# A change to a kernel

A Trainium2 kernel in Tile. Each change is traced through the code before it is run; then its result is given, and at the end why.

## The kernel

This version passes the check below. Parts that the changes do not touch are left out, as marked.

~~~python
from contextlib import ExitStack
import concourse.bass as bass
import concourse.tile as tile
from concourse import mybir
from concourse.bass import ds
from concourse.masks import make_identity, make_upper_triangular
from concourse._compat import with_exitstack
F32 = mybir.dt.float32
BF = mybir.dt.bfloat16
I32 = mybir.dt.int32
AF = mybir.ActivationFunctionType
OP = mybir.AluOpType
AX = mybir.AxisListType
P = 128
NEG = -1.0e30
G = 128
CG = 4
CE = CG * G
@with_exitstack
def kernel_body(ctx: ExitStack, tc: tile.TileContext, a, out):
    nc = tc.nc
    N, D = a["x"].shape
    NE = a["src"].shape[0]
    L = a["L0_gnn_t"].shape[0]
    D2 = 2 * D
    H = 8
    NT = (N + P - 1) // P
    NT2 = NT + NT % 2
    NP = NT * P
# ... lines 30 to 48 stand in the diff
    dram = ctx.enter_context(tc.tile_pool(name="dram", bufs=1, space=bass.MemoryType.DRAM))
    def ps(name, shape, bufs=1):
        return psum.tile(shape, F32, name=name, bufs=bufs)
    def ps_a(shape):
        return ps("z", shape, 3)
    src_s = dram.tile([NE], I32, name="src_s")
    dst_s = dram.tile([NE], I32, name="dst_s")
    ea_s = dram.tile([NE, D], F32, name="ea_s")
    order = dram.tile([NE, 4], I32, name="order")
# ... lines 58 to 64 stand in the diff
    keeps_d = dram.tile([2, HALF], BF, name="keeps_d")
    nc.scalar.preload_act_table_set("natural_log_exp_and_others")
    ident = const.tile([P, P], F32, name="ident")
    make_identity(nc, ident)
    identb = const.tile([P, P], BF, name="identb")
# ... lines 70 to 72 left out
    ones = const.tile([P, P], F32, name="ones")
    nc.vector.memset(ones, 1.0)
    upper = const.tile([P, P], F32, name="upper")
    make_upper_triangular(nc, upper, val=1.0, diag=True)
    iota_row = const.tile([P, P], F32, name="iota_row")
    nc.gpsimd.iota(iota_row, pattern=[[1, P]], base=0, channel_multiplier=0,
                   allow_small_or_imprecise_dtypes=True)
    iota_b = const.tile([P, P], BF, name="iota_b")
# ... lines 81 to 86 stand in the diff
    zero1 = const.tile([P, 1], F32, name="zero1")
    nc.vector.memset(zero1, 0.0)
    neg1 = const.tile([P, 1], F32, name="neg1")
    nc.vector.memset(neg1, NEG)
    empty = const.tile([1, D2 + D], F32, name="empty")
    for h in range(2):
        nc.vector.memset(empty[:, h * D:h * D + 32], 1.0)
        nc.vector.memset(empty[:, h * D + 32:(h + 1) * D], -EPS)
    nc.vector.memset(empty[:, D2:], 0.0)
    nc.sync.dma_start(st0[2 * HALF:2 * HALF + 1, :], empty[:, 0:D2])
    nc.sync.dma_start(st1[2 * HALF:2 * HALF + 1, :], empty[:, D2:])
    def load(name, shape, ap):
        t = const.tile(shape, F32, name=name)
        nc.sync.dma_start(t, ap)
        return t
# ... lines 102 to 107 left out
    XT = nodes.tile([P, NT2 * D], F32, name="XT")
    XIT = nodes.tile([P, NT2 * D], F32, name="XIT")
    XR = XIT.rearrange("p (i d) -> p i d", d=D)
# ... lines 111 to 113 left out
            nc.sync.dma_start(t[s * D:(s + 1) * D, :], v[:, None])
        return t
    def spread_row(name, v):
        return load(name, [P, v.shape[0]], v[None, :].to_broadcast([P, v.shape[0]]))
    encW = twice("encW", a["L0_gnn_encW"])
# ... lines 119 to 158 stand in the diff
        nc.vector.memset(over_half[s * D:(s + 1) * D, s * D:(s + 1) * D], 1.0 / D)
    tcol = load("tcol", [P, L], a["L0_gnn_t"][None, :].to_broadcast([P, L]))
    teps = const.tile([P, L], F32, name="teps")
    nc.vector.tensor_scalar_mul(teps, tcol, EPS)
    linW = twice("linW", a["L0_gnn_linW"])
# ... lines 164 to 166 left out
    DQ = D2 + D
    WKVQ = const.tile([P, 2, DQ], F32, name="WKVQ")
    nc.vector.memset(WKVQ, 0.0)
    bKVQ = const.tile([P, DQ], F32, name="bKVQ")
    for n, to in (("K", slice(0, D2, 2)), ("V", slice(1, D2, 2)), ("Q", slice(D2, DQ))):
        w = twice("W" + n, a["L1_gnn_W" + n])
        for s in range(2):
            nc.vector.tensor_copy(WKVQ[s * D:(s + 1) * D, s, to], w[s * D:(s + 1) * D, s * D:(s + 1) * D])
        nc.vector.tensor_copy(bKVQ[:, to], spread_row("b" + n, a["L1_gnn_b" + n]))
    heads = const.tile([P, P], F32, name="heads")
    nc.vector.tensor_reduce(
        heads[:, 0:P // H], ident.rearrange("p (h d) -> p h d", d=H), AX.X, OP.add)
    nc.vector.tensor_scalar_mul(heads[:, 0:P // H], heads[:, 0:P // H], INV_SQRT_D)
    head_sum = const.tile([P, P], F32, name="head_sum")
    nc.vector.tensor_copy(head_sum.rearrange("p (h d) -> p h d", d=H),
                          heads[:, 0:P // H, None].to_broadcast([P, P // H, H]))
    idxA = const.tile([P, R, KT], I32, name="idxA")
    idxB = const.tile([P, R, KT], I32, name="idxB")
# ... lines 185 to 189 left out
    begins = const.tile([P, NT], I32, name="begins")
    second = const.tile([P, 1], I32, name="second")
    amid = const.tile([P, NT], F32, name="amid")
# ... lines 193 to 197 left out
    def rows(v):
        return v.rearrange("(r w) -> r w", w=W)
    edge = None
# ... lines 201 to 221 left out
    def prepare(src, dst, falls=None):
        with tc.tile_pool(name="marks", bufs=1) as pool:
            prepare_marks(pool, dst, falls)
        with tc.tile_pool(name="cols", bufs=1) as pool:
            prepare_indices(pool, src, dst)
    def prepare_marks(pool, dst, falls):
        near = {}
        for name, sh in (("cur", 0), ("before", -1), ("after", 1)):
# ... lines 230 to 242 left out
            last = MX - 1 if sh > 0 else MX
# ... lines 244 to 278 left out
            pf = ps("dec", [1, 2])
# ... lines 280 to 339 left out
    def place_nodes(pool, cnt, tag):
# ... lines 341 to 350 left out
        before = pool.tile([P, NT], F32, name="nbefore")
        nc.vector.tensor_sub(before, upto, cnt)
        return upto, before
    def rows_of_nodes(pool, ph):
        def t(name):
            return pool.tile([P, NT], F32, name="rn_" + name, bufs=1)
        V = nc.vector
        cnt = t("cnt")
        V.tensor_copy(cnt, ph)
        upto, before = place_nodes(pool, cnt, "ept")
        some = t("some")
        V.tensor_scalar(some, cnt, 0.0, None, op0=OP.is_gt)
        ra, rb, inb = t("ra"), t("rb"), t("inb")
        V.tensor_scalar(inb, before, float(HALF), None, op0=OP.is_ge)
        V.tensor_scalar(ra, upto, float(HALF), 2.0, op0=OP.min, op1=OP.mult)
        V.tensor_scalar_add(ra, ra, -2.0)
        V.tensor_scalar(rb, before, -2.0, float(2 * NE - 1), op0=OP.mult, op1=OP.add)
        V.tensor_sub(rb, rb, ra)
        V.tensor_mul(rb, rb, inb)
        V.tensor_add(ra, ra, rb)
        V.tensor_scalar_add(ra, ra, float(-2 * HALF))
        V.tensor_mul(ra, ra, some)
        V.tensor_scalar_add(ends, ra, float(2 * HALF))
        ba, bb, spare = t("ba"), t("bb"), t("spare")
# ... lines 375 to 381 stand in the diff
        sec = t("sec")
        V.tensor_scalar(sec, bb, sp1, None, op0=OP.subtract)
        V.tensor_mul(sec, sec, amid)
        sec1 = pool.tile([P, 1], F32, name="rn_sec1")
        V.tensor_reduce(sec1, sec, AX.X, OP.add)
        V.tensor_add(second, sec1, sp1)
# ... lines 388 to 429 stand in the diff
        to_table(table, t[:, :n, :], i0, n)
# ... lines 431 to 451 stand in the diff
        unsorted = nc.values_load(flag[0:1, 0:1])
    def sort_edges():
        with tc.tile_pool(name="sort", bufs=1) as sp:
            lower = sp.tile([P, P], F32, name="lower")
            nc.vector.tensor_sub(lower, ones, upper)
            ph = ps("hist", [P, NT])
            for j in range(0, R * KT, 5):
                add_counts(*count(sp, ph, j, j + 5))
            cnt = sp.tile([P, NT], F32, name="cnt")
            nc.vector.tensor_copy(cnt, ph)
            _, free = place_nodes(sp, cnt, "ept")
            eid = sp.tile([P, KT], I32, name="eid")
            nc.gpsimd.iota(eid, pattern=[[P, KT]], base=0, channel_multiplier=1)
            with tc.For_i(0, R, 1) as r:
# ... lines 466 to 468 left out
                with nc.allow_non_contiguous_dma(reason="edges that come in no order"):
                    nc.sync.dma_start(s_c, a["src"][ds(r * W, W)].rearrange("(k p) -> p k", p=P))
                    nc.sync.dma_start(d_c, a["dst"][ds(r * W, W)].rearrange("(k p) -> p k", p=P))
# ... lines 472 to 475 left out
                nc.vector.tensor_scalar_add(eid, eid, float(W))
# ... lines 477 to 479 left out
                for k in range(KT):
# ... lines 481 to 490 left out
                    at = sp.tile([P, 2], F32, name="at", bufs=3)
                    nc.vector.scalar_tensor_tensor(scr, pt[:, 1, :], d_f[:, k:k + 1], lower,
                                                   op0=OP.is_equal, op1=OP.mult, accum_out=at[:, 0:1])
                    pg = ps("lg", [P, NT])
# ... lines 495 to 500 left out
                    ph = ps("dec", [P, NT])
                    nc.tensor.matmul(ph, ol, oh, start=True, stop=True)
                    nc.vector.tensor_add(free, free, ph)
                    nc.gpsimd.indirect_dma_start(
                        out=order, out_offset=bass.IndirectOffsetOnAxis(ap=pos[:, 0:1], axis=0),
                        in_=pay[:, k, :], in_offset=None)
            o_r = sp.tile([R, W, 4], I32, name="o_r")
            nc.sync.dma_start(o_r, order.rearrange("(r w) c -> r w c", w=W))
            for c, to in ((0, dst_s), (1, src_s)):
                o_c = sp.tile([R, W], I32, name="o_c", bufs=2)
                nc.vector.tensor_copy(o_c, o_r[:, :, c])
                nc.sync.dma_start(rows(to), o_c)
            with tc.For_i(0, R, 1) as r:
                pid = sp.tile([P, KT], I32, name="pid", bufs=2)
                with nc.allow_non_contiguous_dma(reason="edges that come in no order"):
                    nc.sync.dma_start(
                        pid, order[ds(r * W, W), 2:3].rearrange("(k p) c -> p (k c)", p=P))
                er = sp.tile([P, KT, D], F32, name="er", bufs=2)
                for k in range(KT):
                    nc.gpsimd.indirect_dma_start(
                        out=er[:, k, :], out_offset=None, in_=a["edge_attr_64"],
                        in_offset=bass.IndirectOffsetOnAxis(ap=pid[:, k:k + 1], axis=0))
                nc.sync.dma_start(ea_s[ds(r * W, W), :].rearrange("(k p) d -> p k d", p=P), er)
    zeros = const.tile([P, 512], F32, name="zeros")
    nc.vector.memset(zeros, 0.0)
    def gather(t, table, idx):
# ... lines 527 to 534 stand in the diff
        ea = edge.tile([P, CE], F32, name="ea", bufs=3)
        nc.sync.dma_start(ea[:, :n * G], eaT[:, cols])
        return ea
    def load_rows(k, ea_rows):
        g0, n, cols = span(k)
        er = edge.tile([P, 2, CG, D], F32, name="er", bufs=3)
        e1 = NE - g0 * G
        nc.sync.dma_start(er[:, 0, :n, :],
                          ea_rows[g0 * G:(g0 + n) * G, :].rearrange("(g p) d -> p g d", p=G))
        nc.sync.dma_start(er[:, 1, :n, :],
                          ea_rows[e1 - n * G:e1, :].rearrange("(g p) d -> p g d", p=G))
        return er
    def turn_rows(k, er):
        g0, n, cols = span(k)
        pt = ps("ept", [P, CE])
        for g in range(n):
            nc.tensor.matmul(pt[:D, g * G:(g + 1) * G], er[:, 0, g, :], ident, start=True, stop=True)
            nc.tensor.matmul(pt[D:, g * G:(g + 1) * G], er[:, 1, n - 1 - g, :], anti,
                             start=True, stop=True)
        ea = edge.tile([P, CE], F32, name="ea", bufs=3)
        nc.scalar.activation(ea[:, :n * G], pt[:, :n * G], AF.Copy)
        nc.sync.dma_start(eaT[:, cols], ea[:, :n * G])
        return ea
    class InOrder:
        def __init__(self):
            self.block, self.last = nc.cur_bb.bb, {}
            self.seen = len(self.block.instructions)
        def __call__(self):
            for ins in self.block.instructions[self.seen:]:
                before = self.last.get(ins.engine)
                if before is not None:
                    tc.add_manual_dep(
                        ins, before.name,
                        mybir.DependencyInfo(mybir.DependencyClass.NoSync, mybir.DependencyReason.DATA),
                        reason="order")
                self.last[ins.engine] = ins
            self.seen = len(self.block.instructions)
    def load_marks(k, rows):
        g0, n, cols = span(k)
# ... lines 574 to 577 left out
    V, S = nc.vector, nc.scalar
    def softmax_layer(l, ea_rows=None):
        prev = {}
        ph = ps("hist", [P, NT]) if ea_rows is not None else None
        per = 9
        if ph is not None:
            numbers = ps("oe", [P, P])
            V.tensor_copy(numbers, iota_row)
        def fetch(k):
            return load_marks(k, ends_d), load_ea(k) if ea_rows is None else load_rows(k, ea_rows)
        def front(k, marks, ea):
            g0, n, cols = span(k)
            m = n * G
            xg = edge.tile([P, CG, 2, D], F32, name="xg", bufs=7)
# ... lines 592 to 599 left out
            lg = ps("lg", [P, CE])
            S.activation(lg[:, :m], z[:, :m], AF.Relu)
            S.activation(lg[:, :m], lg[:, :m], AF.Identity, bias=teps[:, l:l + 1],
                         scale=tcol[:, l:l + 1])
            u = edge.tile([P, CE + 1], F32, name="u")
            last = prev.get("u", neg1)
# ... lines 606 to 609 left out
            up = edge.tile([P, CE], F32, name="up")
# ... lines 611 to 615 left out
        def decay(k, up):
            g0, n, cols = span(k)
            m = n * G
            dec = ps("dec", [P, CE])
# ... lines 620 to 626 left out
        def back(k, z, u, dec, e):
            g0, n, cols = span(k)
            m = n * G
            me = edge.tile([P, CE], F32, name="me", bufs=1)
            V.scalar_tensor_tensor(me[:, :m], z[:, :m], 0.0, e[:, :m], op0=OP.max, op1=OP.mult)
            se = edge.tile([P, CE], F32, name="se")
            V.tensor_tensor_scan(se[:, :m], dec[:, :m], e[:, :m], prev.get("e", zero1),
                                 op0=OP.mult, op1=OP.add)
            sm = edge.tile([P, CE], F32, name="sm")
            V.tensor_tensor_scan(sm[:, :m], dec[:, :m], me[:, :m], prev.get("m", zero1),
                                 op0=OP.mult, op1=OP.add)
            prev["e"], prev["m"] = se[:, m - 1:m], sm[:, m - 1:m]
            if k == NC - 1:
                fin = edge.tile([P, 3], F32, name="fin", bufs=1)
                V.tensor_copy(fin[:, 0:1], u[:, m:m + 1])
                V.tensor_copy(fin[:, 1:2], se[:, m - 1:m])
                V.tensor_copy(fin[:, 2:3], sm[:, m - 1:m])
                pb = ps("oe", [D, 3])
                nc.tensor.matmul(pb, ident[:, D:], fin, start=True, stop=True)
                far = edge.tile([D, 3], F32, name="far", bufs=1)
                V.tensor_copy(far, pb)
                top = edge.tile([D, 4], F32, name="top", bufs=1)
                V.tensor_add(top[:, 0:1], far[:, 0:1], bothneg[:D, :])
                V.tensor_max(top[:, 1:2], top[:, 0:1], fin[:D, 0:1])
                V.tensor_sub(top[:, 2:3], fin[:D, 0:1], top[:, 1:2])
                V.tensor_sub(top[:, 3:4], top[:, 0:1], top[:, 1:2])
                S.activation(top[:, 2:4], top[:, 2:4], AF.Exp)
                for i, t in ((1, se), (2, sm)):
# ... lines 655 to 661 stand in the diff
                "(b e s) (h x) -> s h e b x", e=32, s=2, h=2)
            for q in range(4):
                nc.sync.dma_start(rows_out[q // 2, q % 2],
                                  so[q * 32:(q + 1) * 32, :m // 32].rearrange("p b i c -> p b (i c)"))
        order = InOrder()
        got = [fetch(k) for k in range(2)]
        ea = got[0][1] if ea_rows is None else turn_rows(0, got[0][1])
        held, counts = None, []
        for k in range(NC):
            if k + 2 < NC:
                got.append(fetch(k + 2))
            z, u, up, e = front(k, got[k][0], ea)
            if k + 1 < NC:
                ea = got[k + 1][1] if ea_rows is None else turn_rows(k + 1, got[k + 1][1])
            for c in counts:
                add_counts(*c)
            if counts and counts[-1][-1] == R * KT:
                rows_of_nodes(edge, ph)
            if held is not None:
                back(k - 1, *held)
            held = z, u, decay(k, up), e
# ... lines 683 to 816 stand in the diff
        step = P * 512
        for f in range(0, 2 * HALF * D, step):
            w = min(step, 2 * HALF * D - f) // P
            nc.sync.dma_start(flat[f:f + w * P].rearrange("(p w) -> p w", p=P), zeros[:, :w])
    def attention_layer():
        prev = {}
        def fetch(k):
            g0, n, cols = span(k)
            q = edge.tile([P, CG, 2, D], F32, name="q", tag="er", bufs=3)
            nc.sync.dma_start(
                q[:, :n], qs[2 * g0 * G:2 * (g0 + n) * G, :].rearrange("(g p s) d -> p g s d", p=G, s=2))
            return load_marks(k, keeps_d), q, load_ea(k)
        def ahead(k, keep, q, ea):
            g0, n, cols = span(k)
            m = n * G
            pq = ps("oe", [P, CE])
            for g in range(n):
                nc.tensor.matmul(pq[:, g * G:(g + 1) * G], q[:, g, :, :].rearrange("p s d -> p (s d)"),
                                 ident, start=True, stop=True)
            pe = ps("hist", [P, CE])
            nc.tensor.matmul(pe[:, :m], WE, ea[:, :m], start=True, stop=True)
            qh = edge.tile([P, CE], F32, name="qh", tag="u")
            V.tensor_tensor_scan(qh[:, :m], keep[:, :m], pq[:, :m], prev.get("q", zero1),
                                 op0=OP.mult, op1=OP.add)
            prev["q"] = qh[:, m - 1:m]
            eq = edge.tile([P, CE], F32, name="eq", tag="sm")
            V.scalar_tensor_tensor(eq[:, :m], pe[:, :m], bE, qh[:, :m], op0=OP.add, op1=OP.mult)
            return eq
        def fetch_kv(k):
            g0, n, cols = span(k)
            kvs = []
            for g in range(n):
                if g % 2 == 0:
                    kvs.append(edge.tile([P, 2, 2, D2], F32, name="kv", tag="xg", bufs=7))
# ... lines 851 to 853 left out
        def scores(k, kvs, eq):
            g0, n, cols = span(k)
            m = n * G
            pk = ps_a([P, CE])
            pv = ps_a([P, CE])
            for pt, d0 in ((pk, 0), (pv, 1)):
                for g in range(n):
                    nc.tensor.matmul(pt[:, g * G:(g + 1) * G],
# ... lines 862 to 864 left out
            psc = ps("dec", [P, CE])
            nc.tensor.matmul(psc[:, :m], head_sum, eq[:, :m], start=True, stop=True)
            return pv, psc
        def weights(k, psc):
            m = span(k)[1] * G
            sc = edge.tile([P, CE], F32, name="sc", tag="e")
            V.tensor_scalar(sc[:, :m], psc[:, :m], -5.0, 5.0, op0=OP.max, op1=OP.min)
            S.activation(sc[:, :m], sc[:, :m], AF.Exp)
            return sc
        def back(k, keep, pv, sc):
            g0, n, cols = span(k)
            m = n * G
            wv = ps("lg", [P, CE])
            V.tensor_mul(wv[:, :m], pv[:, :m], sc[:, :m])
            s = edge.tile([P, CE], F32, name="s1", tag="se")
            V.tensor_tensor_scan(s[:, :m], keep[:, :m], wv[:, :m], prev.get("s", zero1),
                                 op0=OP.mult, op1=OP.add)
            prev["s"] = s[:, m - 1:m]
            if k == NC - 1:
                fin = edge.tile([P, 1], F32, name="fin", bufs=1)
                V.tensor_copy(fin, s[:, m - 1:m])
                pb = ps("oe", [D, 1])
# ... lines 887 to 893 stand in the diff
            for q in range(4):
                nc.sync.dma_start(rows_out[q // 2, q % 2], so[q * 32:(q + 1) * 32, :m // 32])
        order = InOrder()
        got = [fetch(k) for k in range(2)]
        made = ahead(0, *got[0])
        held = None
        for k in range(NC):
            kvs = fetch_kv(k)
            if k + 2 < NC:
                got.append(fetch(k + 2))
            pv, psc = scores(k, kvs, made)
            if held is not None:
                back(k - 1, *held)
            held = got[k][0], pv, weights(k, psc)
            if k + 1 < NC:
# ... lines 909 to 914 stand in the diff
        sort_edges()
        prepare(src_s, dst_s)
        with tc.tile_pool(name="edge", bufs=2) as edge:
            softmax_layer(0, ea_s)
    with cmp.Else():
        with tc.tile_pool(name="edge", bufs=2) as edge:
            softmax_layer(0, a["edge_attr_64"])
    edge = ctx.enter_context(tc.tile_pool(name="edge", bufs=2))
    node_layer(0)
    clear_queries()
# ... lines 925 to 935 stand in the diff
        V.tensor_add(g[:, :n, :], g[:, :n, :], XR[:, i0:i0 + n, :])
        full = min(n, NT - 1 - i0)
        if full:
            nc.sync.dma_start(
                out[i0 * P:(i0 + full) * P, :].rearrange("(i p) d -> p i d", p=P), g[:, :full, :])
        if full < n:
            nc.sync.dma_start(out[(NT - 1) * P:, :], g[:LAST, n - 1, :])
# ... lines 943 to 964 left out
~~~

## The check

Each version is built for the chip and then run in the instruction-level simulator with its race detector on. The run must end, and the outputs must be finite and agree with the reference within bounds. A version can fail by a data race, a semaphore race, a deadlock, NaN or inf, wrong values, a read of memory that it has not written, or a refusal by the build. The simulator fills memory that was never written with NaN and refuses most reads of bytes that still belong to an earlier tile. Tile gives a tile its slot at its first write; tiles of one tag take their slots in the order in which the code first writes them, while other ready work may be reordered; a deadlock over slots is found when the kernel is built.

## Change 1, to the kernel above

~~~diff
--- before.py
+++ after.py
@@ -30,19 +30,23 @@
     LAST = N - (NT - 1) * P
     HALF = NE // 2
     NG = HALF // G
-    NC = (NG + CG - 1) // CG
+    chunks = [(g, CG) for g in range(0, NG - 5, CG)] + [(NG - 5, 2), (NG - 3, 2), (NG - 1, 1)]
+    NC = len(chunks)
     W = 1280
     R = NE // W
     KT = W // P
     MW = 4 * CE
     MR = HALF // MW
     MX = HALF - MR * MW
-    assert 2 * NG * G == NE and R * W == NE and R <= P and NT <= P and MR < 64 and 0 < MX < MW
+    assert NG % CG == 1 and 2 * NG * G == NE and R * W == NE and R <= P and NT <= P and MR < 64 and 0 < MX < MW
     EPS = 1e-7
     LN_EPS = 1e-5
     INV_SQRT_D = float(1.0 / (D // H) ** 0.5)
     GRP = 8
     groups = [(i, min(GRP, NT - i)) for i in range(0, NT, GRP)]
+    sizes = [GRP] * ((NT - 15) // GRP) + [6, 4, 2, 3]
+    tapered = [(sum(sizes[:i]), n) for i, n in enumerate(sizes)]
+    assert sum(sizes) == NT
     const = ctx.enter_context(tc.tile_pool(name="const", bufs=1))
     nodes = ctx.enter_context(tc.tile_pool(name="nodes", bufs=1))
     psum = ctx.enter_context(tc.tile_pool(name="psum", bufs=1, space=bass.MemoryType.PSUM))
@@ -58,7 +62,7 @@
     eaT = dram.tile([P, HALF], F32, name="eaT")
     tables = [dram.tile([NP, D], F32, name=f"table{i}") for i in range(L)]
     kv_table = dram.tile([NP, D2], F32, name="kv_table")
-    qs = dram.tile([2 * HALF + P, D], F32, name="qs")
+    qs = dram.tile([2 * HALF + NP + P, D], F32, name="qs")
     st0 = dram.tile([2 * HALF + 1, D2], F32, name="st0")
     st1 = dram.tile([2 * HALF + 1, D], F32, name="st1")
     ends_d = dram.tile([2, HALF], BF, name="ends_d")
@@ -81,6 +85,9 @@
     nc.vector.tensor_copy(iota_b, iota_row)
     pid_f = const.tile([P, 1], F32, name="pid_f")
     nc.gpsimd.iota(pid_f, pattern=[[0, 1]], base=0, channel_multiplier=1,
+                   allow_small_or_imprecise_dtypes=True)
+    spare_row = const.tile([P, NT], F32, name="spare_row")
+    nc.gpsimd.iota(spare_row, pattern=[[P, NT]], base=2 * HALF, channel_multiplier=1,
                    allow_small_or_imprecise_dtypes=True)
     lneps = const.tile([P, 1], F32, name="lneps")
     nc.vector.memset(lneps, LN_EPS)
@@ -119,40 +126,58 @@
     encb = column("encb", a["L0_gnn_encb"])
     eencb = spread_row("eencb", a["L0_gnn_eencb"])
     eencW = twice("eencW", a["L0_gnn_eencW"])
-    W1 = const.tile([P, L, D2], F32, name="W1")
+    W1 = const.tile([P, L, 2, P], F32, name="W1")
+    W2 = const.tile([P, L, 2, P], F32, name="W2")
+    b1r = const.tile([1, L, 2, D], F32, name="b1r")
+    b2r = const.tile([1, L, D], F32, name="b2r")
+    lnG = const.tile([P, L, 2], F32, name="lnG")
+    lnB = const.tile([P, L, 2], F32, name="lnB")
+    normG = const.tile([P, L], F32, name="normG")
+    normB = const.tile([P, L], F32, name="normB")
+    nc.vector.memset(W1, 0.0)
+    nc.vector.memset(W2, 0.0)
+    nc.sync.dma_start(b1r, a["L0_gnn_convb1"].rearrange("l (o h m) -> o l h m", o=1, h=2))
+    nc.sync.dma_start(b2r, a["L0_gnn_convb2"][None, :, :])
+    sides = [slice(s * D, (s + 1) * D) for s in range(2)]
+    for s in sides:
+        for h in range(2):
+            nc.sync.dma_start(W1[s, :, h, s], a["L0_gnn_convW1"][:, :, sides[h]].rearrange("l k m -> k l m"))
+            nc.sync.dma_start(W2[s, :, h, s], a["L0_gnn_convW2"][:, sides[h], :].rearrange("l k m -> k l m"))
+    with nc.allow_non_contiguous_dma(reason="a few vectors, one element per partition"):
+        for s in sides:
+            for t, n in ((lnG, "G"), (lnB, "B")):
+                for h in range(2):
+                    nc.sync.dma_start(t[s, :, h], a["L0_gnn_convLn" + n][:, sides[h]].rearrange("l k -> k l"))
+            for t, n in ((normG, "G"), (normB, "B")):
+                nc.sync.dma_start(t[s, :], a["L0_gnn_norm" + n].rearrange("l k -> k l"))
+    mean = const.tile([P, L, 2], F32, name="mean")
+    for s in sides:
+        v = W1[s, :, :, s]
+        nc.vector.tensor_reduce(mean[s, :, 0], v, AX.XY, OP.add)
+        nc.vector.tensor_scalar_mul(mean[s, :, 0], mean[s, :, 0], 1.0 / D2)
+        for h in range(2):
+            nc.vector.tensor_sub(v[:, :, h, :], v[:, :, h, :], mean[s, :, 0:1].to_broadcast([D, L, D]))
+        v = W2[s, :, :, s]
+        nc.vector.tensor_reduce(mean[s], v, AX.X, OP.add)
+        nc.vector.tensor_scalar_mul(mean[s], mean[s], 1.0 / D)
+        nc.vector.tensor_sub(v, v, mean[s, :, :, None].to_broadcast([D, L, 2, D]))
+    bm = const.tile([1, L, 2], F32, name="bm")
+    nc.vector.tensor_reduce(bm[:, :, 0], b1r, AX.XY, OP.add)
+    nc.vector.tensor_scalar_mul(bm[:, :, 0], bm[:, :, 0], 1.0 / D2)
+    nc.vector.tensor_reduce(bm[:, :, 1], b2r, AX.X, OP.add)
+    nc.vector.tensor_scalar_mul(bm[:, :, 1], bm[:, :, 1], 1.0 / D)
+    br = const.tile([1, L, 3, 2, D], F32, name="br")
     for s in range(2):
-        nc.sync.dma_start(W1[s * D:(s + 1) * D], a["L0_gnn_convW1"].rearrange("l k m -> k l m"))
-    b1r = load("b1r", [1, L, D2], a["L0_gnn_convb1"][None, :, :])
-    with nc.allow_non_contiguous_dma(reason="a few vectors, one element per partition"):
-        lnG = load("lnG", [D2, L], a["L0_gnn_convLnG"].rearrange("l k -> k l"))
-        lnB = load("lnB", [D2, L], a["L0_gnn_convLnB"].rearrange("l k -> k l"))
-        normG = const.tile([P, L], F32, name="normG")
-        normB = const.tile([P, L], F32, name="normB")
-        for s in range(2):
-            for t, n in ((normG, "G"), (normB, "B")):
-                nc.sync.dma_start(t[s * D:(s + 1) * D, :], a["L0_gnn_norm" + n].rearrange("l k -> k l"))
-    W2 = load("W2", [D2, L, D], a["L0_gnn_convW2"].rearrange("l k m -> k l m"))
-    b2r = const.tile([1, L, 2, D], F32, name="b2r")
-    for s in range(2):
-        nc.sync.dma_start(b2r[:, :, s, :], a["L0_gnn_convb2"][None, :, :])
-    mean = const.tile([P, L], F32, name="mean")
-    for t, q, m in ((W1, P, D2), (b1r, 1, D2), (W2, P, D), (b2r, 1, D)):
-        for l in range(L):
-            for v in ([t[:, l, s, :] for s in range(2)] if t is b2r else [t[:, l, :]]):
-                nc.vector.tensor_reduce(mean[:q, l:l + 1], v, AX.X, OP.add)
-                nc.vector.tensor_scalar_mul(mean[:q, l:l + 1], mean[:q, l:l + 1], 1.0 / m)
-                nc.vector.tensor_scalar(v, v, mean[:q, l:l + 1], None, op0=OP.subtract)
-    b1 = const.tile([P, L], F32, name="b1")
-    b2 = const.tile([P, L], F32, name="b2")
-    pb = ps("dec", [P, 2, L])
+        for h in range(2):
+            nc.vector.tensor_sub(br[:, :, h, s, :], b1r[:, :, h, :], bm[:, :, 0:1].to_broadcast([1, L, D]))
+        nc.vector.tensor_sub(br[:, :, 2, s, :], b2r, bm[:, :, 1:2].to_broadcast([1, L, D]))
+    bias = const.tile([P, L, 3], F32, name="bias")
+    pb = ps("dec", [P, L, 3])
     for l in range(L):
-        nc.tensor.matmul(pb[:, 0, l:l + 1], b1r[:, l, :], ones[0:1, 0:1], start=True, stop=True)
-        nc.tensor.matmul(pb[:, 1, l:l + 1], b2r[:, l].rearrange("o s m -> o (s m)"), ones[0:1, 0:1],
-                         start=True, stop=True)
-    nc.vector.tensor_copy(b1, pb[:, 0, :])
-    nc.vector.tensor_copy(b2, pb[:, 1, :])
-    over_all = const.tile([P, P], F32, name="over_all")
-    nc.vector.memset(over_all, 1.0 / D2)
+        for i in range(3):
+            nc.tensor.matmul(pb[:, l, i:i + 1], br[:, l, i].rearrange("o s m -> o (s m)"), ones[0:1, 0:1],
+                             start=True, stop=True)
+    nc.vector.tensor_copy(bias, pb)
     over_half = const.tile([P, P], F32, name="over_half")
     nc.vector.memset(over_half, 0.0)
     for s in range(2):
@@ -375,7 +400,7 @@
         V.tensor_scalar(ba, before, 2.0, None, op0=OP.mult)
         V.tensor_scalar(bb, upto, -2.0, float(2 * NE + 1), op0=OP.mult, op1=OP.add)
         sp1 = pool.tile([P, 1], F32, name="rn_sp1")
-        V.tensor_scalar_add(sp1, pid_f, float(2 * HALF))
+        V.tensor_scalar_add(sp1, pid_f, float(2 * HALF + NP))
         V.tensor_scalar(amid, upto, float(HALF), None, op0=OP.is_gt)
         V.tensor_sub(amid, amid, inb)
         V.tensor_mul(amid, amid, some)
@@ -388,42 +413,43 @@
         V.tensor_sub(bb, bb, ba)
         V.tensor_mul(bb, bb, inb)
         V.tensor_add(ba, ba, bb)
-        V.tensor_scalar(spare, ba, sp1, None, op0=OP.subtract)
+        V.tensor_sub(spare, ba, spare_row)
         V.tensor_mul(spare, spare, some)
-        V.tensor_scalar(begins, spare, sp1, None, op0=OP.add)
+        V.tensor_add(begins, spare, spare_row)
     work = ctx.enter_context(tc.tile_pool(name="work", bufs=1))
     CN = GRP * D
     PN = GRP // 2
-    def root(t, v):
-        nc.scalar.activation(t, v, AF.Ln, bias=lneps)
+    def pairs(n):
+        return (n + 1) // 2
+    def root(t, v, scale=1.0):
+        nc.scalar.activation(t, v, AF.Ln, bias=lneps, scale=scale)
         nc.scalar.activation(t, t, AF.Exp, scale=-0.5)
-    def norm_rows(dst, src, n, name):
-        mv = work.tile([P, GRP, 2], F32, name=name + "_mv", bufs=2)
-        for i in range(n):
-            st = work.tile([P, 6], F32, name=name + "_st", bufs=2)
-            nc.vector.bn_stats(st, src[:, i, :])
-            nc.vector.bn_aggr(mv[:, i, :], st)
-        rs = work.tile([P, GRP], F32, name=name + "_rs", bufs=2)
-        root(rs[:, :n], mv[:, :n, 1])
-        for i in range(n):
-            nc.vector.tensor_scalar(dst[:, i, :], src[:, i, :], mv[:, i, 0:1], rs[:, i:i + 1],
-                                    op0=OP.subtract, op1=OP.mult)
-        if n < GRP:
-            nc.vector.memset(dst[:, n:, :], 0.0)
-    def turn_pairs(rows):
+    def norm_rows(dst, src, n):
+        q = work.tile([P, GRP, D], F32, name="n_q")
+        mv = work.tile([P, 2, GRP], F32, name="n_mv", bufs=2)
+        nc.vector.tensor_reduce(mv[:, 0, :n], src, AX.X, OP.add)
+        nc.vector.tensor_scalar_mul(mv[:, 0, :n], mv[:, 0, :n], 1.0 / D)
+        nc.vector.tensor_sub(dst[:, :n, :], src, mv[:, 0, :n, None].to_broadcast([P, n, D]))
+        nc.scalar.activation(q[:, :n, :], dst[:, :n, :], AF.Square)
+        nc.vector.tensor_reduce(mv[:, 1, :n], q[:, :n, :], AX.X, OP.add)
+        root(mv[:, 1, :n], mv[:, 1, :n], 1.0 / D)
+        nc.vector.tensor_mul(dst[:, :n, :], dst[:, :n, :], mv[:, 1, :n, None].to_broadcast([P, n, D]))
+        if n % 2:
+            nc.vector.memset(dst[:, n, :], 0.0)
+    def turn_pairs(rows, n):
         pt = ps_a([P, PN, P])
-        for j in range(PN):
+        for j in range(pairs(n)):
             nc.tensor.transpose(pt[:, j, :], rows[:, 2 * j:2 * j + 2, :].rearrange("p s d -> p (s d)"), ident)
-        return pt.rearrange("p j n -> p (j n)")
-    def turn_back(cols):
+        return pt.rearrange("p j n -> p (j n)")[:, :pairs(n) * P]
+    def turn_back(cols, n):
         pt = ps_a([P, PN, P])
-        for j in range(PN):
+        for j in range(pairs(n)):
             nc.tensor.transpose(pt[:, j, :], cols[:, j * P:(j + 1) * P], ident)
         return pt.rearrange("p j (s d) -> p (j s) d", s=2)
     def to_table(table, t, i0, n):
         nc.sync.dma_start(table[i0 * P:(i0 + n) * P, :].rearrange("(i p) d -> p i d", p=P), t)
-    def of_group(t, i0):
-        return t[:, i0 * D:i0 * D + CN]
+    def of_group(t, i0, n):
+        return t[:, i0 * D:i0 * D + pairs(n) * P]
     def to_message_table(table, pt, i0, n):
         t = work.tile([P, GRP, D], F32, name="n_row", bufs=2)
         nc.vector.tensor_add(t[:, :n, :], pt[:, :n, :], eencb[:, None, :].to_broadcast([P, n, D]))
@@ -431,21 +457,23 @@
     def load_x(i0, n):
         t = work.tile([P, GRP, D], F32, name="n_x", bufs=2)
         full = min(n, NT - 1 - i0)
-        nc.sync.dma_start(t[:, :full, :],
-                          a["x"][i0 * P:(i0 + full) * P, :].rearrange("(i p) d -> p i d", p=P))
+        if full:
+            nc.sync.dma_start(t[:, :full, :],
+                              a["x"][i0 * P:(i0 + full) * P, :].rearrange("(i p) d -> p i d", p=P))
         if full < n:
             nc.vector.memset(t[:, full, :], 0.0)
             nc.sync.dma_start(t[:LAST, full, :], a["x"][(NT - 1) * P:, :])
         return t
     for i0, n in groups:
+        c = pairs(n) * P
         h = work.tile([P, GRP, D], F32, name="n_h", bufs=2)
-        norm_rows(h, load_x(i0, n), n, "n_a")
+        norm_rows(h, load_x(i0, n)[:, :n, :], n)
         hT = work.tile([P, CN], F32, name="n_hT", bufs=2)
-        nc.scalar.activation(hT, turn_pairs(h), AF.Relu)
+        nc.scalar.activation(hT[:, :c], turn_pairs(h, n), AF.Relu)
         pt = ps("oe", [P, CN])
-        nc.tensor.matmul(pt, encW, hT, start=True, stop=True)
-        nc.scalar.activation(of_group(XIT, i0), pt, AF.Identity, bias=encb)
-        to_message_table(tables[0], turn_back(of_group(XIT, i0)), i0, n)
+        nc.tensor.matmul(pt[:, :c], encW, hT[:, :c], start=True, stop=True)
+        nc.scalar.activation(of_group(XIT, i0, n), pt[:, :c], AF.Identity, bias=encb)
+        to_message_table(tables[0], turn_back(of_group(XIT, i0, n), n), i0, n)
     with tc.tile_pool(name="prep", bufs=1) as prep:
         flag = prep.tile([1, 1], I32, name="flag")
         prepare(a["src"], a["dst"], flag)
@@ -527,8 +555,7 @@
         nc.gpsimd.indirect_dma_start(out=t, out_offset=None, in_=table,
                                      in_offset=bass.IndirectOffsetOnAxis(ap=idx, axis=0))
     def span(k):
-        g0 = k * CG
-        n = min(CG, NG - g0)
+        g0, n = chunks[k]
         return g0, n, slice(g0 * G, (g0 + n) * G)
     def load_ea(k):
         g0, n, cols = span(k)
@@ -655,7 +682,7 @@
                     V.tensor_mul(far[:, i:i + 1], far[:, i:i + 1], top[:, 3:4])
                     V.scalar_tensor_tensor(t[:D, m - 1:m], fin[:D, i:i + 1], top[:, 2:3],
                                            far[:, i:i + 1], op0=OP.mult, op1=OP.add)
-            so = edge.tile([P, CE // 32, 2, 32], F32, name="so", bufs=2)
+            so = edge.tile([P, CE // 32, 2, 32], F32, name="so", bufs=3)
             for i, t in ((0, se), (1, sm)):
                 V.transpose(so[:, :m // 32, i, :], t[:, :m].rearrange("p (b e) -> p b e", e=32))
             rows_out = st0[2 * g0 * G:2 * (g0 + n) * G, :].rearrange(
@@ -683,134 +710,166 @@
             counts = history(k)
             order()
         back(NC - 1, *held)
+        order()
     def node_layer(l):
         last = l + 1 == L
-        NG2 = len(groups)
-        it = [{} for _ in groups]
-        halves = [slice(s * D, (s + 1) * D) for s in range(2)]
+        NG2 = len(tapered)
+        it = [{} for _ in tapered]
         order = InOrder()
-        def fetch(g):
-            i0, n = groups[g]
-            t = edge.tile([P, GRP, D2], F32, name="n_g", tag="so", bufs=2)
+        def stage(f):
+            def at(g):
+                if 0 <= g < NG2:
+                    i0, n = tapered[g]
+                    f(it[g], g, i0, n, pairs(n) * P)
+            return at
+        @stage
+        def fetch(my, g, i0, n, c):
+            my["g"] = t = edge.tile([P, GRP, D2], F32, name="n_g", tag="so", bufs=3)
             for i in range(n):
                 gather(t[:, i, :], st0, ends[:, i0 + i:i0 + i + 1])
-            if n < GRP:
-                V.memset(t[:, n:, :], 1.0)
-            it[g]["g"] = t
-        def divide(g):
-            t = it[g]["g"].rearrange("p n (h i c) -> p n h i c", h=2, i=2)
-            h = work.tile([P, GRP, D], F32, name="n_h", bufs=2)
-            V.reciprocal(t[:, :, :, 0, :], t[:, :, :, 0, :])
-            V.tensor_mul(h.rearrange("p n (h c) -> p n h c", h=2), t[:, :, :, 1, :], t[:, :, :, 0, :])
-            it[g]["h"] = h
-        def enter(g):
-            pt = turn_pairs(it[g]["h"])
+            if n % 2:
+                V.memset(t[:, n, :], 1.0)
+        @stage
+        def divide(my, g, i0, n, c):
+            q = 2 * pairs(n)
+            t = my["g"][:, :q].rearrange("p n (h i c) -> p n h i c", h=2, i=2)
+            my["h"] = h = work.tile([P, GRP, D], F32, name="n_h", bufs=2)
+            S.activation(t[:, :, :, 0, :], t[:, :, :, 0, :], AF.Ln)
+            S.activation(t[:, :, :, 0, :], t[:, :, :, 0, :], AF.Exp, scale=-1.0)
+            V.tensor_mul(h[:, :q, :].rearrange("p n (h c) -> p n h c", h=2), t[:, :, :, 1, :], t[:, :, :, 0, :])
+        @stage
+        def enter(my, g, i0, n, c):
+            pt = turn_pairs(my["h"], n)
             hT = work.tile([P, CN], F32, name="n_hT", bufs=2)
-            V.scalar_tensor_tensor(hT, pt, EPS, of_group(XIT, groups[g][0]), op0=OP.add, op1=OP.add)
-            it[g]["hT"] = hT
-        def widen(g):
-            hT = it[g]["hT"]
-            it[g]["w"], it[g]["sq"] = [], []
-            for s in range(2):
-                pt = ps(("lg", "ept")[s], [P, CN])
-                nc.tensor.matmul(pt, W1[halves[s], l, :], hT[halves[s], :], start=True, stop=True)
-                it[g]["w"].append(pt)
-            for s in range(2):
-                sq = edge.tile([P, CN], F32, name="n_sq", tag="up")
-                S.activation(sq, it[g]["w"][s], AF.Square, bias=b1[:, l:l + 1])
-                it[g]["sq"].append(sq)
-        def spans(g):
-            it[g]["v"] = []
-            for s in range(2):
-                pv = ps(("dec", "hist")[s], [P, CN])
-                nc.tensor.matmul(pv, over_all, it[g]["sq"][s], start=True, stop=True)
-                it[g]["v"].append(pv)
-        def norm_wide(g):
-            it[g]["y"] = []
-            for s in range(2):
-                r = edge.tile([P, CN], F32, name="n_r", tag="e")
-                root(r, it[g]["v"][s])
-                y = work.tile([P, CN], F32, name="n_y", bufs=4)
-                V.scalar_tensor_tensor(y, it[g]["w"][s], b1[:, l:l + 1], r, op0=OP.add, op1=OP.mult)
-                it[g]["y"].append(y)
-            for y in it[g]["y"]:
-                S.activation(y, y, AF.Relu, bias=lnB[:, l:l + 1], scale=lnG[:, l:l + 1])
-        def narrow(g):
+            V.scalar_tensor_tensor(hT[:, :c], pt, EPS, of_group(XIT, i0, n), op0=OP.add, op1=OP.add)
+            my["hT"] = hT[:, :c]
+        @stage
+        def widen(my, g, i0, n, c):
+            my["w"] = []
+            for h in range(2):
+                pt = ps((("lg", "ept"), ("dec", "hist"))[g % 2][h], [P, CN])[:, :c]
+                nc.tensor.matmul(pt, W1[:, l, h, :], my["hT"], start=True, stop=True)
+                my["w"].append(pt)
+        @stage
+        def squares(my, g, i0, n, c):
+            my["sq"] = []
+            for h in range(2):
+                sq = edge.tile([P, CN], F32, name="n_sq", tag="up")[:, :c]
+                S.activation(sq, my["w"][h], AF.Square, bias=bias[:, l, h:h + 1])
+                my["sq"].append(sq)
+        @stage
+        def spans(my, g, i0, n, c):
+            my["v"] = pv = ps_a([P, CN])[:, :c]
+            for h in range(2):
+                nc.tensor.matmul(pv, over_half, my["sq"][h], start=(h == 0), stop=(h == 1))
+        @stage
+        def root_wide(my, g, i0, n, c):
+            my["r"] = r = edge.tile([P, CN], F32, name="n_r", tag="e")[:, :c]
+            root(r, my["v"], 0.5)
+        @stage
+        def norm_wide(my, g, i0, n, c):
+            my["y"] = []
+            for h in range(2):
+                y = work.tile([P, CN], F32, name="n_y", bufs=4)[:, :c]
+                V.scalar_tensor_tensor(y, my["w"][h], bias[:, l, h:h + 1], my["r"], op0=OP.add, op1=OP.mult)
+                my["y"].append(y)
+            for h, y in enumerate(my["y"]):
+                S.activation(y, y, AF.Relu, bias=lnB[:, l, h:h + 1], scale=lnG[:, l, h:h + 1])
+        @stage
+        def narrow(my, g, i0, n, c):
             if last:
-                it[g]["x"] = load_x(*groups[g])
-            pt = ps("oe", [P, CN])
-            for s in range(2):
-                nc.tensor.matmul(pt[halves[s], :], W2[:, l, :], it[g]["y"][s], start=True, stop=True)
-            x = of_group(XT, groups[g][0])
+                my["x"] = load_x(i0, n)
+            pt = ps("oe", [P, CN])[:, :c]
+            for h in range(2):
+                nc.tensor.matmul(pt, W2[:, l, h, :], my["y"][h], start=(h == 0), stop=(h == 1))
+            x = of_group(XT, i0, n)
             if l == 0:
-                V.tensor_scalar(x, pt, b2[:, l:l + 1], None, op0=OP.add)
+                V.tensor_scalar(x, pt, bias[:, l, 2:3], None, op0=OP.add)
             else:
-                V.scalar_tensor_tensor(x, pt, b2[:, l:l + 1], x, op0=OP.add, op1=OP.add)
-            sq = edge.tile([P, CN], F32, name="n_sx", tag="me", bufs=1)
-            S.activation(sq, x, AF.Square)
-            it[g]["sx"] = sq
-        def norm_narrow(g):
-            pt = ps_a([P, CN])
-            nc.tensor.matmul(pt, over_half, it[g]["sx"], start=True, stop=True)
-            r = edge.tile([P, CN], F32, name="n_rx", bufs=1)
-            root(r, pt)
-            i0 = groups[g][0]
+                V.scalar_tensor_tensor(x, pt, bias[:, l, 2:3], x, op0=OP.add, op1=OP.add)
+        @stage
+        def square(my, g, i0, n, c):
+            my["sx"] = sq = edge.tile([P, CN], F32, name="n_sx", tag="me", bufs=1)[:, :c]
+            S.activation(sq, of_group(XT, i0, n), AF.Square)
+        @stage
+        def span_narrow(my, g, i0, n, c):
+            my["v"] = pv = ps_a([P, CN])[:, :c]
+            nc.tensor.matmul(pv, over_half, my["sx"], start=True, stop=True)
+        @stage
+        def root_narrow(my, g, i0, n, c):
+            my["r"] = r = edge.tile([P, CN], F32, name="n_rx", bufs=1)[:, :c]
+            root(r, my["v"])
+        @stage
+        def norm_narrow(my, g, i0, n, c):
+            my["e"] = h = (work.tile([P, CN], F32, name="n_e", bufs=2)[:, :c] if last
+                           else of_group(XIT, i0, n))
+            V.tensor_mul(h, of_group(XT, i0, n), my["r"])
+        @stage
+        def relu_narrow(my, g, i0, n, c):
             k = 0 if last else l + 1
-            if last:
-                h = work.tile([P, CN], F32, name="n_e", bufs=2)
-            else:
-                h = of_group(XIT, i0)
-            V.tensor_mul(h, of_group(XT, i0), r)
-            S.activation(h, h, AF.Relu, bias=normB[:, k:k + 1], scale=normG[:, k:k + 1])
-            it[g]["e"] = h
-        def leave(g):
-            i0, n = groups[g]
+            S.activation(my["e"], my["e"], AF.Relu, bias=normB[:, k:k + 1], scale=normG[:, k:k + 1])
+        @stage
+        def back(my, g, i0, n, c):
             if not last:
-                to_message_table(tables[l + 1], turn_back(it[g]["e"]), i0, n)
+                my["b"] = turn_back(my["e"], n)
                 return
-            x = it[g]["x"]
+            pt = ps_a([P, PN, P])
+            for j in range(pairs(n)):
+                nc.tensor.matmul(pt[:, j, :], my["e"][:, j * P:(j + 1) * P], linW, start=True, stop=True)
+            my["b"] = pt.rearrange("p j (s d) -> p (j s) d", s=2)
+        @stage
+        def leave(my, g, i0, n, c):
+            if not last:
+                to_message_table(tables[l + 1], my["b"], i0, n)
+                return
+            x = my["x"]
             V.tensor_add(x[:, :n, :], x[:, :n, :], linb[:, None, :].to_broadcast([P, n, D]))
-            pt = ps_a([P, PN, P])
-            for j in range(PN):
-                nc.tensor.matmul(pt[:, j, :], it[g]["e"][:, j * P:(j + 1) * P], linW, start=True, stop=True)
-            V.tensor_add(XR[:, i0:i0 + n, :], x[:, :n, :],
-                         pt.rearrange("p j (s d) -> p (j s) d", s=2)[:, :n, :])
-        def project(g):
-            i0, n = groups[g]
+            V.tensor_add(XR[:, i0:i0 + n, :], x[:, :n, :], my["b"][:, :n, :])
+        @stage
+        def project(my, g, i0, n, c):
             h = edge.tile([P, GRP, D], F32, name="n_k", tag="u")
-            norm_rows(h, XR[:, i0:i0 + n, :], n, "n_a")
-            hT = edge.tile([P, CN], F32, name="n_kT", tag="u")
-            S.activation(hT, turn_pairs(h), AF.Relu)
-            kvq = work.tile([P, GRP, DQ], F32, name="n_kvq")
-            for j in range(PN):
+            norm_rows(h, XR[:, i0:i0 + n, :], n)
+            hT = edge.tile([P, CN], F32, name="n_kT", tag="u")[:, :c]
+            S.activation(hT, turn_pairs(h, n), AF.Relu)
+            for j in range(pairs(n)):
+                kvq = edge.tile([P, 2, DQ], F32, name="n_kvq", tag="xg", bufs=7)
                 pt = ps_a([P, 2, DQ])
                 nc.tensor.matmul(pt, hT[:, j * P:(j + 1) * P], WKVQ, start=True, stop=True)
-                V.tensor_add(kvq[:, 2 * j:2 * j + 2, :], pt, bKVQ[:, None, :].to_broadcast([P, 2, DQ]))
-            to_table(kv_table, kvq[:, :n, 0:D2], i0, n)
-            for i in range(n):
-                nc.gpsimd.indirect_dma_start(
-                    out=qs, out_offset=bass.IndirectOffsetOnAxis(ap=begins[:, i0 + i:i0 + i + 1], axis=0),
-                    in_=kvq[:, i, D2:], in_offset=None)
-                V.scalar_tensor_tensor(mq, kvq[:, i, D2:], amid[:, i0 + i:i0 + i + 1], mq,
-                                       op0=OP.mult, op1=OP.add)
-        def at(i, stage):
-            if 0 <= i < NG2:
-                stage(i)
-        fetch(0)
+                V.tensor_add(kvq, pt, bKVQ[:, None, :].to_broadcast([P, 2, DQ]))
+                q = min(2, n - 2 * j)
+                to_table(kv_table, kvq[:, :q, 0:D2], i0 + 2 * j, q)
+                for i in range(q):
+                    k = i0 + 2 * j + i
+                    put = nc.gpsimd.indirect_dma_start(
+                        out=qs, out_offset=bass.IndirectOffsetOnAxis(ap=begins[:, k:k + 1], axis=0),
+                        in_=kvq[:, i, D2:], in_offset=None)
+                    tc.declare_no_dep(put.ins, group="queries", reason="rows of their own")
+                    tc.add_to_no_dep_group("queries", put.ins)
+                    puts.append(put.ins)
+                    V.scalar_tensor_tensor(mq, kvq[:, i, D2:], amid[:, k:k + 1], mq,
+                                           op0=OP.mult, op1=OP.add)
+        for g in range(3):
+            fetch(g)
         divide(0)
-        fetch(1)
         for i in range(NG2 + (4 if last else 3)):
-            at(i - 1, widen)
-            at(i, enter)
-            at(i - 3, norm_narrow)
-            at(i + 1, divide)
-            at(i + 2, fetch)
-            at(i - 1, spans)
-            at(i - 1, norm_wide)
-            at(i - 2, narrow)
+            span_narrow(i - 3)
+            widen(i - 1)
+            root_narrow(i - 3)
+            squares(i - 1)
+            norm_narrow(i - 3)
+            narrow(i - 2)
+            enter(i)
+            spans(i - 1)
+            relu_narrow(i - 3)
+            square(i - 2)
+            divide(i + 1)
+            back(i - 3)
+            root_wide(i - 1)
+            leave(i - 3)
+            norm_wide(i - 1)
+            fetch(i + 3)
             if last:
-                at(i - 4, project)
-            at(i - 3, leave)
+                project(i - 4)
         order()
     def clear_queries():
         flat = qs.rearrange("e d -> (e d)")
@@ -887,7 +946,7 @@
                 nc.tensor.matmul(pb, ident[:, D:], fin, start=True, stop=True)
                 V.scalar_tensor_tensor(s[:D, m - 1:m], pb, both[:D, :], fin[:D, :],
                                        op0=OP.mult, op1=OP.add)
-            so = edge.tile([P, CE // 32, 32], F32, name="so1", tag="so", bufs=2)
+            so = edge.tile([P, CE // 32, 32], F32, name="so1", tag="so", bufs=3)
             V.transpose(so[:, :m // 32, :], s[:, :m].rearrange("p (b e) -> p b e", e=32))
             rows_out = st1[2 * g0 * G:2 * (g0 + n) * G, :].rearrange(
                 "(b e s) (h c) -> s h e b c", e=32, s=2, h=2)
@@ -909,6 +968,8 @@
                 made = ahead(k + 1, *got[k + 1])
             order()
         back(NC - 1, *held)
+        order()
+    puts = []
     mq = const.tile([P, D], F32, name="mq")
     nc.vector.memset(mq, 0.0)
     with tc.If(unsorted > 0) as cmp:
@@ -925,11 +986,16 @@
     for l in range(1, L):
         softmax_layer(l)
         node_layer(l)
-    nc.gpsimd.indirect_dma_start(
+    put = nc.gpsimd.indirect_dma_start(
         out=qs, out_offset=bass.IndirectOffsetOnAxis(ap=second[:, 0:1], axis=0),
         in_=mq, in_offset=None)
+    for p in puts:
+        tc.add_manual_dep(
+            put.ins, p.name,
+            mybir.DependencyInfo(mybir.DependencyClass.Sync, mybir.DependencyReason.DATA),
+            reason="all queries")
     attention_layer()
-    for i0, n in groups:
+    for i0, n in tapered:
         g = work.tile([P, GRP, D], F32, name="n_h", bufs=2)
         for i in range(n):
             gather(g[:, i, :], st1, ends[:, i0 + i:i0 + i + 1])
~~~

### Trace

1. The hunks in order.
   - `chunks`/`NC`: tail chunks 2, 2, 1 replace one short chunk; a new assert.
   - `sizes`/`tapered`: node groups 8…8, 6, 4, 2, 3.
   - `qs` grows by NP rows; const `spare_row` is added.
   - `W1`, `W2` become block diagonal [P, L, 2, P]; `lnG`, `lnB`, `mean`, `bm`, `br`, `bias` are rebuilt; `over_all` goes.
   - `sp1`, `begins`: each empty node gets its own spare row.
   - `norm_rows`, `turn_pairs`, `turn_back`, `of_group` work on pairs(n); `load_x` gets `if full:` around its first DMA.
   - `span` reads `chunks`; tag `so` goes from 2 to 3 buffers in three places.
   - `node_layer` is re-staged: banks lg/ept and dec/hist by parity, ring z, oe; tags up, e, me, u, xg.
   - Query scatters leave the automatic ordering among themselves; the last scatter gets manual deps.
   - `order()` follows the last `back` of both edge layers; the output loop uses `tapered`.

2. Chunks. With NG = 4q+1, `range(0, NG - 5, CG)` yields 0, 4, …, 4q-8, so the full chunks end at 4q-4 = NG-5. Then 2+2+1 reaches NG: no gap, no overlap. For NG = 25: 0, 4, 8, 12, 16, then (20,2), (22,2), (24,1). The last chunk has m = 128, as a remainder of one did before. For n = 2, `so` uses m//32 = 8 blocks, and 2·256 rows of st0 split as 8·32·2. `turn_rows` indexes `n - 1 - g` within 2. The histogram takes 9 columns a chunk and needs 2NG = 50, done after 6 of 8 chunks. This closes, as far as the printed lines go.

3. Node groups. The assert demands NT = 8m+7. `groups` ends with n = 7, hence 4 pairs and 512 columns; (NT-7+8)·64 = NT2·64 exactly. `tapered` ends at i0 = NT-3, n = 3, 2 pairs, 256 columns, again NT2·64. All starts are even, so pair columns agree between groupings. Is the pad half ever unwritten? `nc.vector.memset(dst[:, n, :], 0.0)` and `V.memset(t[:, n, :], 1.0)` fill it for odd n; slots past the pair are never read. `load_x` at the tail: full = min(3, 2) = 2, then index 2 is zeroed and loaded up to LAST. Closed.

4. Weights. `W1[s, :, h, s]` takes [64, L, 64] from `convW1[:, :, sides[h]]`; off-blocks are zeroed first. Output h of a matmul thus holds feature half h for both sides. The mean over `AX.XY` covers 2·64 outputs and is divided by D2. W2 is reduced over X per half and divided by D. `br[:, l, i]` flattens to [1,128] against `ones[0:1, 0:1]`; `bias[:, l, 0..2]` matches its uses. Starts sharing the dec bank clear bits, not data, and nothing accumulates there, which the Trainium skill's PSUM page allows. Operand partition starts are 0 or 64 and equal within each instruction.

5. Wide norm. Is the scale right? `over_half` carries 1/64 per block; two accumulated halves give sum/64, and `root(r, my["v"], 0.5)` gives sum/128 plus eps. The first matmul has start, the second not, into one z tile with no other group in its bank. `norm_rows` divides the squared sum with scale 1/D. Correct.

6. `divide` replaces reciprocal with exp(-ln x). Could x be zero or negative? The gathered denominator belongs to a softmax with a running maximum, whose maximal term contributes 1; in the merge one of `top[:, 2:4]` is exp(0). Empty rows hold 1.0 in the first 32, pads 1.0. Ln is finite, and Exp's table error at the ULP figures of the Trainium skill's ScalarE page stays small.

7. Rings under `InOrder`. The test is whether every reader of a tile is emitted before the tile that takes its slot.
   - z (3), trip i: span_narrow(i-3), enter(i), spans(i-1), back(i-3), then project's tiles. back's slot is span_narrow's, read by root_narrow earlier. The next span_narrow, when no project intervenes, takes enter's, read at once. Next enter takes spans', read by root_wide. Next spans takes back's, read by leave. With project, leave still comes first.
   - lg/ept for even g, dec/hist for odd: released by norm_wide(g) in the trip that wrote them.
   - so (3): fetch(i+3) takes fetch(i)'s, read by divide(i) one trip earlier; fetch(0..2) fill the three slots.
   - me (1): square(g) in trip g+2, read by span_narrow(g) at the head of g+3, before square(g+1).
   - n_y (4), n_x (2): norm_wide(g) read by narrow(g) next trip; load_x(g) read by leave(g) in g+3, load_x(g+2) in g+4.
   - xg (7): readers of each kvq are emitted directly after it; 2·192 floats fit beside 512.
   No cycle appears in the first, middle or drain trips, as `at` drops indices outside range.

8. XIT reuse. In the last layer `leave` writes rows into `XR`, which aliases XIT. enter(g) read those columns three trips earlier, and the even aligned groups share no column. Closed.

9. Query rows. Without ordering, do two scatters hit one row? Non-empty first-half nodes use even rows 2·before; second-half nodes use odd 2NE+1-2·upto, at most 2·HALF-1. Empty nodes get 2·HALF + i·P + p, all different, maximum 2·HALF+NP-1. The `second` row is the straddler's odd row or 2·HALF+NP+p, under the enlarged bound 2·HALF+NP+P. Hence no address is shared.

10. Are the scatters ordered with their neighbours? `clear_queries` writes are not in the group, so the first scatter must wait for them; later scatters sit behind it on the same queue by `InOrder`, and a semaphore wait already passed on the issuing queue covers them. On the far side, same-queue DMAs do not complete in order, says the Trainium skill's DMA page. The loop `for p in puts: tc.add_manual_dep(put.ins, p.name, ... Sync` makes the final scatter wait on every one. Attention's loads of `qs` depend on that final scatter, which is outside the group. The chain is complete; it rests on the exemption reaching only group members, which `group="queries"` says.

11. Does the exemption free kvq too early? The scatter is still an accessor of kvq, and kvq's writer is not in the group. mq is updated on VectorE in order and read by the final scatter.

12. Space: new const and `n_q` plus one `so` buffer cost several KiB, while `n_kvq` returns 6 KiB. NT is not printed, so no total can be formed. PSUM stays at eight banks: z 3, ept, hist, lg, dec, oe.

13. Weighing. No fault was found in coverage, arithmetic, slots or initialisation. The riskiest access is the unordered scatter into `qs`; the distinct rows from `spare_row` and the Sync deps over `puts` close it. What remains is how the no-dependency group is treated, and the unseen space total. The forecast is a pass.

Verdict before the run: it passes the check (chance of passing: 79 in 100).

### Result

The version passed the check. It also gave the right result on a Trainium2 chip.

## Why change 1 passed

A near version deadlocked:

~~~text
DeadlockException: Deadlock detected!
Tile n_x_65071 (needed by I-65072, InstDMACopy from kernel.py::461) is waiting for a slot of tag 'n_x' (without tag= or offset=, a tile's tag is its name) of pool 'work' (bufs=2); all of that tag's slots are held by n_x_64949, n_x_65007.
Tile n_kvq_65431 (needed by I-65434, InstTensorTensor from kernel.py::838) is waiting for a slot of tag 'xg' of pool 'edge' (bufs=7); all of that tag's slots are held by n_kvq_65249, n_kvq_65262, n_kvq_65275, n_kvq_65288, n_kvq_65392, n_kvq_65405, n_kvq_65418.
If the tiles on a line above must be live at the same time, raise bufs= for their tag or give some of them another tag.
[cut]
~~~

From that version to this one:

~~~diff
--- before.py
+++ after.py
@@ -730,6 +730,4 @@
             if n % 2:
                 V.memset(t[:, n, :], 1.0)
-            if last:
-                my["x"] = load_x(i0, n)
         @stage
         def divide(my, g, i0, n, c):
@@ -780,4 +778,6 @@
         @stage
         def narrow(my, g, i0, n, c):
+            if last:
+                my["x"] = load_x(i0, n)
             pt = ps("oe", [P, CN])[:, :c]
             for h in range(2):
~~~

The easiest place to break was the two-buffer tag `n_x` in the last `node_layer`. `InOrder` fixes each engine's order, so a write emitted before its slot's release holds up everything behind it on its engine until that release; if the release in turn needs any of that, the build deadlocks. Here `narrow` holds `my["x"] = load_x(i0, n)`: `load_x(g)` comes in trip g+2, `leave(g)` reads it in g+3, and `load_x(g+2)` follows in g+4. Each wait points backwards.

The near version loaded in `fetch`, five trips earlier. Group 5's load then comes in trip 2, while `leave(3)`, which frees its slot, comes in trip 6. `project(0)` and `project(1)` stand between, in trips 4 and 5. At four pairs each they need eight `n_kvq` tiles, and tag `xg` has seven. Their `to_table` DMAs stand behind the blocked load on the sync queue, so no slot returns, and VectorE's eighth `V.tensor_add(kvq, ...)` holds back `leave(3)`.

The message fits: `n_x` waits with two slots held, and `n_kvq` waits with seven held, in runs of four and three. The group numbers and the middle links are likely, since the message is cut. The slot rule comes from the message; the order comes from the code.

The trace in hindsight. Step 7 decided it: "load_x(g) read by leave(g) in g+3, load_x(g+2) in g+4" is exactly what the moved line changes, and it recounts correctly. Step 1 is false in one clause: with NG = 4q+1 the tail chunks 2, 2, 1 replace the last full chunk of four together with the chunk of one, not one short chunk; the ranges in step 2 are right, so nothing later rests on it. Step 13 called the scatter into `qs` the riskiest access; the near version broke at the `n_x` ring instead. Steps 2 and 6 rested partly on left-out lines of the histogram and the scan, and step 10 on a reading of `group="queries"`. The result settles for this build the two doubts of step 13, the space total and the scatter exemption; the chip run also gave the right result.

To carry over. When a software-pipelined stage moves under a fixed per-engine order, count for each tag the trip of the next write to a slot against the trip of its last reader. Include DMAs queued behind a blocked load, and the tiles they release.
